# A change to a kernel

A Trainium2 kernel in raw Bass. Each change is traced through the code before it is run; then its result is given, and at the end why.

## The inputs

The reference program's inputs, by name, type and shape:

~~~text
x: float32 [1, 128, 256]
ctx_1024: float32 [1, 12544, 256]
mask_SxS2_ik0: int32 [128, 12544]
mask_BxSxS2_ff0: float32 [1, 128, 12544]
L0_xattn_W: float32 [256, 512]
L0_xattn_b: float32 [256]
L0_attn_ln_g: float32 [256]
L0_attn_ln_b: float32 [256]
L0_attn_W_qkv: float32 [256, 768]
L0_attn_b_qkv: float32 [768]
L0_attn_W_gate: float32 [256, 256]
L0_attn_b_gate: float32 [256]
L0_attn_W_proj: float32 [256, 256]
L0_attn_b_proj: float32 [256]
L0_ffn_Wg: float32 [8, 256]
L0_ffn_W1: float32 [8, 704, 256]
L0_ffn_W2: float32 [8, 704, 256]
L0_ffn_W3: float32 [8, 256, 704]
L1_xattn_w_sim: float32 [768]
L1_xattn_b_sim: float32 [1]
L1_xattn_W_qv: float32 [1024, 256]
L1_xattn_b_qv: float32 [256]
L1_attn_Wk: float32 [256, 256]
L1_attn_Wq: float32 [256, 256]
L1_attn_Wv: float32 [256, 256]
L1_attn_Wu: float32 [256, 256]
L1_attn_kln_w: float32 [16]
L1_attn_kln_b: float32 [16]
L1_attn_qln_w: float32 [16]
L1_attn_qln_b: float32 [16]
L1_ffn_ln_gamma: float32 [256]
L1_ffn_ln_beta: float32 [256]
L1_ffn_fc1_q: int32 [256, 1024]
L1_ffn_fc1_scales: float32 [2, 1024]
L1_ffn_fc1_bias: float32 [1024]
L1_ffn_fc2_q: int32 [1024, 256]
L1_ffn_fc2_scales: float32 [8, 256]
L1_ffn_fc2_bias: float32 [256]
L2_xattn_Wq: float32 [256, 256]
L2_xattn_bq: float32 [256]
L2_xattn_Wk: float32 [256, 256]
L2_xattn_bk: float32 [256]
L2_xattn_Wv: float32 [256, 256]
L2_xattn_bv: float32 [256]
L2_xattn_Wo: float32 [256, 256]
L2_xattn_bo: float32 [256]
L2_attn_Wq: float32 [256, 256]
L2_attn_Wk: float32 [256, 256]
L2_attn_Wv: float32 [256, 256]
L2_attn_Wo: float32 [256, 256]
L2_ffn_gate_w: float32 [8, 256]
L2_ffn_expert_bias: float32 [8]
L2_ffn_w_up: float32 [8, 1024, 256]
L2_ffn_w_down: float32 [8, 256, 1024]
L3_xattn_Wq: float32 [256, 256]
L3_xattn_Wk: float32 [256, 256]
L3_xattn_Wv: float32 [256, 256]
L3_xattn_Wo: float32 [256, 256]
L3_attn_q: float32 [256]
L3_attn_k: float32 [256]
L3_attn_log_decay: float32 [16]
L3_attn_norm_weight: float32 [256]
L3_attn_o_w: float32 [256, 256]
L3_ffn_gate_w: float32 [8, 256]
L3_ffn_wi_gate: float32 [8, 1024, 256]
L3_ffn_wi_up: float32 [8, 1024, 256]
L3_ffn_wo: float32 [8, 256, 1024]
~~~

## The kernel

This version passes the check below. Parts that the changes do not touch are left out, as marked.

~~~python
from contextlib import ExitStack
import numpy as np
import concourse.bass as bass
import concourse.mybir as mybir
F32 = mybir.dt.float32
F32R = mybir.dt.float32r
I32 = mybir.dt.int32
ALU = mybir.AluOpType
ACT = mybir.ActivationFunctionType
X = mybir.AxisListType.X
P = 128
D = 256
# ... lines 13 to 61 left out
    for layer in layers:
        add(layer, **(NORM if layer != "L3a" else {"dve": ["var", "xn"], "pool": ["rstd"]}))
        if layer == "L0x":
            add(layer, dve=["mean"], pe=["out"])
        elif layer == "L0a":
            add(layer, **NORM2)
            add(layer, pe=["gate_ps", "qkv_ps", "qkT_ps", "A", "num_ps", "out"],
                dve=["g", "qk", "qpar", *[f"AT{b}" for b in range(4)], "oT"], act=["sig"])
        elif layer == "L2a":
            add(layer, pe=["qkv_ps", "qkT_ps", "A", "num_ps", "out"],
                dve=["neg", "qk", "qpar", *[f"AT{b}" for b in range(4)], "oT"], act=["elu"])
        elif layer == "L1a":
            add(layer, pe=["qkv_ps", "qkT_ps", "S", *[f"turned{b}" for b in range(4)], "num_ps", "out"],
                dve=["var2", "qk", "qpar", *[f"sm{b}" for b in range(4)], "oT", "w"],
                act=["std2", "p0", "p1", "pT0", "p2", "pT1", "p3", "pT2", "pT3"])
        elif layer == "L3a":
            add(layer, pe=["oT_ps", "sum_ps", "out"], dve=["oT", "sq", "var2"], pool=["rstd2"])
        elif layer == "L1x":
            add(layer, dve=["A", "AT", "fold", "m", "max", "gmax", "bat", "f2", "total", "f0", "f1", "f1T"],
                pe=["AT_ps", "fold_ps", "m_ps", "hc_ps", "f2T_ps", "total_ps", "f0T_ps", "f1T_ps", "out"],
                pool=["gmax"], act=["bat", "f2T", "f0T"])
        elif layer == "L1f":
            add(layer, **NORM2)
            add(layer, pe=["z_ps0", "z_ps1", "yT_ps0", "yT_ps1", "out"], dve=["z0", "z1", "yT0"],
                act=["y0", "y1", "yT1"])
        elif layer in ("L2x", "L3x"):
            add(layer, pe=["q_ps", "qT_ps"], dve=["q", "q4"])
            if layer == "L3x":
                add(layer, dve=["ln", "decays"], act=[f"decay{n}" for n in range(NP)])
            add(layer, **TAIL)
        elif layer == "L0f":
            add(layer, pe=["logit"], dve=["weights"])
        elif layer == "L2f":
            add(layer, pe=["logit"], dve=["abs", "logit", "weights", "onep", "var3"], act=["prob", "e", "ln1p"],
                pool=["rstd3"])
        elif layer == "L3f":
            add(layer, pe=["logit", "pos", "tokens", "back"], dve=["logit", "onehot", "slots", "tokens", "weighted"],
                act=["prob", "tokens", "back"])
        add(layer, dve=["end"])
    return lists
TB = CH // P
PAIRS = NC * NP
KEY_UNITS = CH // (HC // 2)
VALUE_UNITS = TB // 2
TURNS = 2 * TB // 4
HR = P // 2
KEY_COPIES = 4
EARLY = 1
DECAYS_AT = 3 * NP
KEPT = {"L2x": [4, 0, 2, 2, 7, 2, 7], "L3x": [0] * 7}
DIRECT = {"L2x": 1, "L3x": 3}
LATE = [(0, 2), (0, 3), (6, 5), (6, 6)]
KEY_STEPS = [(hf, nb) for hf in range(KD) for nb in range(KEY_UNITS)]
VALUE_STEPS = {"L2x": {0: 2, 2: 3, 3: 4, 4: 5, 6: 6}, "L3x": {j: j for j in range(VALUE_UNITS)}}
RING = 3
# ... lines 117 to 124 stand in the diff
        self.kept = KEPT[layer]
        self.values = range(self.kept[0] + DIRECT[layer], VALUE_UNITS)
        units = [("K", 0, 0, nb) for nb in range(KEY_UNITS)] + [("V", 0, b) for b in self.values]
        units += [("K", 0, 1, nb) for nb in range(KEY_UNITS)]
        for m in range(PAIRS):
            at = 2 if self.values_of(m) else 3
            units += [("T", m, g) for g in range(at)] + [self.values_of(m)] + [("T", m, g) for g in range(at, TURNS)]
            if quad_turned(m) is not None:
                units.append(("O", quad_turned(m)))
            units.append(self.keys_of(m))
        units.append(("O", PAIRS // QUAD - 1))
        self.units = [u for u in units if u]
        self.at = {u: i for i, u in enumerate(self.units)}
# ... lines 138 to 144 stand in the diff
            return None
        return ("V", c + 1, self.steps[j])
    def keys_of(self, m):
# ... lines 148 to 154 stand in the diff
SPOTS = [u for u in HELD if u not in LATE]
FIRST_OUT = PASSING + AFTER[0:5]
HELD_AT = 4480
IN_ARENA = (NK - HELD_AT) // (2 * D)
IN_MASK = (CH - KD * D) // (2 * D)
IN_WIDE = 2
WIDE_AT = 3 * 4352
assert len(SPOTS) <= IN_ARENA + IN_MASK + IN_WIDE + 1
PLANS = {layer: Plan(layer) for layer in VALUE_STEPS}
def build(nc, a, layers=LAYERS):
    ctx = ExitStack()
    with ctx:
        def sb(name, shape, dt=F32):
            return ctx.enter_context(nc.sbuf_tensor(name, shape, dt))
        def sem(name):
            return ctx.enter_context(nc.semaphore(name))
        S4 = ctx.enter_context(nc.psum_tensor("S4", [P, 4, BANK], F32))
        T2 = ctx.enter_context(nc.psum_tensor("T2", [P, 2, BANK], F32))
        O2 = ctx.enter_context(nc.psum_tensor("O2", [P, 2, BANK], F32))
        S4f = S4[:, :, :].rearrange("p b n -> p (b n)")
        x = sb("x", [P, D])
        xn = sb("xn", [P, D])
        x2 = sb("x2", [P, D])
        xT = sb("xT", [P, KD, P])
        x2T = sb("x2T", [P, KD, P])
        consts = sb("consts", [P, sum(CONSTS.values())])
        slots = [max(sum(PACKS[n].values()) for n in LAYERS[i::2]) for i in range(2)]
        decays_at = sum(PACKS["L3a"][n] for n in ("proj", "log_decay", "norm"))
        assert decays_at + H * P <= slots[0]
        packs = [sb(f"packs{i}", [P, slots[i]]) for i in range(2)]
        packs1_used = max(sum(PACKS[n].values()) for n in ("L2a", "L3x", "L3f"))
        assert packs1_used + CH <= slots[1]
        arena_at = nc.sbuf_base
        arena = sb("arena", [P, NK])
        ctx_in = sb("ctx_in", [P, 2, KD, HC])
        sc = sb("sc", [P, 3, CH])
        pT_at = nc.sbuf_base
        pT2 = sb("pT", [P, 2 * CH])
        pT = pT2[:, 0:4 * BANK].rearrange("p (b n) -> p b n", b=4)
        o_sb = sb("o_sb", [P, BANK])
        mask_bias = sb("mask_bias", [P, CH])
        wide_at = nc.sbuf_base
        wide = sb("wide", [P, NP * CH])
        fb = wide[:, 0:2 * 3 * KD * 1024].rearrange("p (b n) -> p b n", b=2)
        work_at = nc.sbuf_base
        work = sb("work", [P, 1536])
        small = sb("small", [P, 512])
        q_par = [pT2[:, i * D:(i + 1) * D].rearrange("p (k n) -> p k n", k=KD) for i in range(2)]
        early_wv = mask_bias[:, 0:KD * D].rearrange("p (k n) -> p k n", k=KD)
        vv = arena[:, KD * CH:KD * CH + 2 * TB * D].rearrange("p (b t d) -> p b t d", b=2, t=TB)
        at = KD * CH + 2 * TB * D
        mask_in = arena[:, at:at + CH]
        assert at + CH <= NK
        keys_hl = nc.alloc_sbuf_tensor_at("keys_hl", [P, 2, CH], F32R, offset=arena_at)
        keys4 = nc.alloc_sbuf_tensor_at("keys4", [P, NP, CH], F32R, offset=wide_at)
# ... lines 210 to 257 left out
        at = 0
# ... lines 259 to 314 left out
        for layer in layers:
# ... lines 316 to 319 left out
            elif layer == "L1x":
                sems(layer, "ctx_in0", "ctx_in1", "ctx_in2", "ctx_in3", "s_ready", "s_taken", "p_ready", "nat_in0", "nat_in1", "nat_in2", "nat_in3", "moved", "lowered", "t_ready", "t_dve", "t_act",
                     "pv_ready")
            elif layer in ("L2x", "L3x"):
                sems(layer, "ctx_in0", "ctx_in1", "mask_in", "mask_taken", "up_taken", "keys_in00", "keys_in01",
                     "keys_in10", "keys_in11", "s_ready", "s_taken", "p_ready", "t_ready", "t_dve", "t_act", "pv_done", "o_taken",
# ... lines 326 to 329 left out
            elif layer == "L3f":
                sems(layer, *[f"{n}_in{b}" for n in ("up", "down") for b in range(4)], "g_ready", "act_done", "h_ready",
                     "t_ready", "t_dve", "t_act", "y_ready", "y_taken")
            elif layer in FF:
                sems(layer, *[f"{n}_in{b}" for n in ("up", "down") for b in range(HELD_BUFFERS[layer])], "g_ready",
                     "act_done", "h_ready", "t_act", "y_ready", "y_taken")
# ... lines 336 to 353 left out
        def _(sp):
# ... lines 355 to 402 left out
            for i, layer in enumerate(layers):
# ... lines 404 to 456 left out
                elif layer in ("L2x", "L3x"):
# ... lines 458 to 481 left out
                    def load_keys(c, hf, half):
                        sp.wait_ge(s["t_dve"], plan.emptied(("K", c, hf, 2 * half + 1)))
# ... lines 484 to 595 left out
        def _(pe):
# ... lines 597 to 697 left out
                done("pe", transposes(T2[:, 1], x2, KD), f"{layer}.x2T_ps")
            def tail(layer, wait):
                if layer == "L2x":
                    early("L3x", 0, S4[:, 0])
                else:
                    warm(S4[:, 0], wait)
                need(pe, "dve", f"{layer}.o")
                done("pe", transposes(T2[:, 1], x2, KD), f"{layer}.oT_ps")
                need(pe, "dve", f"{layer}.oT")
                done("pe", product(O2[:, 0, 0:D], oT, pk(layer, "proj", KD)), f"{layer}.out")
            def qkv(layer, src, wait):
                w = pk(layer, "qkv", KD)
                if layer == "L2a":
                    pe.wait_ge(L["L3x"]["early_taken"], 1)
                elif layer == "L0a":
                    pe.wait_ge(L["L0x"]["after_taken"], 3)
                product(S4[:, 0], src, w[:, :, 0:2 * D])
                done("pe", product(S4[:, 1, 0:D], src, w[:, :, 2 * D:3 * D]), f"{layer}.qkv_ps")
                if layer == "L0a":
                    after(3, T2[:, 1])
                    after(4, O2[:, 1])
                    after(5, S4[:, 3], 2)
                if layer == "L1a":
                    for b, bank in enumerate((T2[:, 1], O2[:, 0], O2[:, 1], T2[:, 1])):
                        early("L2x", b, bank, max(b - 2, 0))
                elif layer == "L2a":
                    early("L3x", 2, T2[:, 1])
                warm(S4[:, 2], wait)
                need(pe, "dve", f"{layer}.qk")
                done("pe", transposes(T2[:, 0], work, 2 * KD), f"{layer}.qkT_ps")
            def heads_products(layer, stage):
                for k in range(KD):
                    for odd in range(2):
                        for g in range(4):
                            own, s = slice(32 * g, 32 * g + 32), 2 * k + odd
                            kT, qT = halfT[own, k, :], q_par[odd][own, k, :]
                            last = mm(by_slot[:, s, g, :], *((qT, kT) if stage == "S" else (kT, qT)), start=True, stop=True)
                done("pe", last, f"{layer}.{stage}")
            def outputs(k, weights):
                for rows, of in ((0, v_par), (D, [ones16[:, 0:2 * DH], ones16[:, DH:3 * DH]])):
                    for odd in range(2):
                        for g in range(4):
                            at = k * P + 32 * g if rows == 0 else 0
                            last = mm(O2[32 * g:32 * g + 32, 1, rows + k * P:rows + (k + 1) * P],
                                      of[odd][:, at:at + 32], weights[:, 2 * k + odd, g, :],
                                      start=(odd == 0), stop=(odd == 1))
                return last
            def project(layer):
                need(pe, "dve", f"{layer}.oT")
                done("pe", product(O2[:, 0, 0:D], oT, pk(layer, "proj", KD)), f"{layer}.out")
            def cross(layer):
                s = L[layer]
                plan = PLANS[layer]
                wq, wk, wv = (pk(layer, n, KD) for n in ("wq", "wk", "wv"))
# ... lines 752 to 758 stand in the diff
                    bank_free(u)
                    for k in range(KD):
                        last = mm(ring(plan, u)[:, 0:HC // 2], wk[:, k, hf * P:(hf + 1) * P],
                                  ctx_in[:, nb // 2, k, (nb % 2) * (HC // 2):(nb % 2 + 1) * (HC // 2)],
                                  start=(k == 0), stop=(k == KD - 1))
                    last.then_inc(s["t_ready"], 1)
                def value_unit(c, b):
                    u = ("V", c, b)
                    pe.wait_ge(s[f"ctx_in{(2 * b + 1) // (TB // 2)}"], 16 * (c + 1))
                    bank_free(u)
                    for t in (2 * b, 2 * b + 1):
                        half, at = divmod(t, TB // 2)
                        for k in range(KD):
                            last = mm(ring(plan, u)[:, (t % 2) * D:(t % 2 + 1) * D], ctx_in[:, half, k, at * P:(at + 1) * P],
                                      wv[:, k, :], start=(k == 0), stop=(k == KD - 1))
                    last.then_inc(s["t_ready"], 1)
                def scores(m, half):
                    c, j = divmod(m, NP)
                    if j % (NP // 2) == 0:
                        pe.wait_ge(s[f"keys_in{j // (NP // 2)}{half}"], KEY_COPIES * 16 * (c + 1))
                    if m or half:
                        pe.wait_ge(s["s_taken"], 4 * m + 2 * half)
                    for n0, n1 in ((0, BANK), (BANK, HC)):
                        for i in range(2):
                            own = slice(HR * i, HR * (i + 1))
                            last = mm(S4f[:, i * 2 * BANK + n0:i * 2 * BANK + n1], q4[own, j, :],
                                      keys4[own, j, half * HC + n0:half * HC + n1], start=True, stop=True)
                    last.then_inc(s["s_ready"], 1)
                def turn(m, g):
                    u = ("T", m, g)
                    if g == 0:
                        pe.wait_ge(s["p_ready"], 2 * m + 1)
                    if 4 * g < TB <= 4 * g + 3:
                        pe.wait_ge(s["p_ready"], 2 * m + 2)
                    bank_free(u)
                    for t in range(4):
                        i, b = divmod(4 * g + t, TB)
                        last = nc.tensor.transpose(ring(plan, u)[:, t * P:(t + 1) * P],
                                                   weights_of(2 * m + i)[:, b * P:(b + 1) * P], ident)
                    last.then_inc(s["t_ready"], 1)
                def multiply(m):
                    c, j = divmod(m, NP)
                    if j == 0:
                        if c == EARLY:
                            pe.wait_ge(s["early_taken"], VALUE_UNITS)
                        else:
                            if plan.kept[c]:
                                pe.wait_ge(s["held_in"], 16 * sum(1 for k in plan.kept[0:c + 1] if k))
                            if plan.kept[c] < VALUE_UNITS:
                                pe.wait_ge(s["t_act"], plan.emptied(("V", c, VALUE_UNITS - 1)))
                    if m % QUAD == 0 and m:
# ... lines 810 to 819 stand in the diff
                            last = mm(O2[32 * g:32 * g + 32, 1, at:at + P], vv[:, c % 2, b, j * 32:(j + 1) * 32],
                                      pT2[:, t * P:(t + 1) * P], start=(n == 0), stop=(n == TB // 2 - 1))
                    last.then_inc(s["pv_done"], 1)
                def turn_quad(quad):
                    u = ("O", quad)
                    pe.wait_ge(s["o_taken"], quad + 1)
                    bank_free(u)
                    transposes(ring(plan, u), o_sb, 4).then_inc(s["t_ready"], 1)
                need(pe, "dve", f"{layer}.xT")
                for nb in range(KEY_UNITS):
                    key_unit(0, 0, nb)
                done("pe", product(O2[:, 1, 0:D], xT, wq), f"{layer}.q_ps")
                need(pe, "dve", f"{layer}.q")
                for half in range(2):
                    last = transposes(S4[:, half], work[:, BANK * (half + 1):BANK * (half + 2)], 4)
                done("pe", last, f"{layer}.qT_ps")
                for b in plan.values:
                    value_unit(0, b)
                need(pe, "dve", f"{layer}.q4")
                for half in range(2):
                    scores(0, half)
# ... lines 841 to 851 stand in the diff
                            scores(m + 1, 0)
                        turn(m, 1)
                    for g in range(2, 6):
                        turn(m, g)
                    if m + 1 < PAIRS:
                        scores(m + 1, 1)
                    turn(m, TURNS - 1)
                    if quad_turned(m) is not None:
                        turn_quad(quad_turned(m))
                    if plan.keys_of(m):
                        key_unit(*plan.keys_of(m)[1:])
                    multiply(m)
                turn_quad(PAIRS // QUAD - 1)
                tail(layer, 11)
            def dispatched(layer):
                s = L[layer]
                F = FF[layer]
                warm(S4[:, 0], 14)
                need(pe, "dve", f"{layer}.onehot")
                mm(O2[:, 1, 0:E], C["causal"], one0, start=True, stop=True)
                done("pe", mm(O2[:, 1, E:2 * E], C["causal"], one1, start=True, stop=True), f"{layer}.pos")
                warm(S4[:, 0], 10)
                need(pe, "dve", f"{layer}.slots")
                for k in range(KD):
                    last = mm(T2[:, k], xn[:, k * P:(k + 1) * P], place, start=True, stop=True)
                done("pe", last, f"{layer}.tokens")
                def up(p):
                    for j in range(2):
                        for i in range(2):
                            pe.wait_ge(s[f"up_in{(2 * p + i) % 4}"], 16 * (p // 2 + 1))
                        for n in range(2):
                            for k in range(KD):
                                for i in range(2):
                                    w = expert_up((2 * p + i) % 4).rearrange("p (j k n) -> p j k n", j=2, k=KD)
                                    at = (2 * p + i) * SLOTS
                                    last = mm(S4[i * SLOTS:(i + 1) * SLOTS, 2 * j + n], tokensT[:, k, at:at + SLOTS],
                                              w[:, j, k, n * BANK:(n + 1) * BANK], start=(k == 0), stop=(k == KD - 1))
                        last.then_inc(s["g_ready"], 1)
                def turn(p):
                    pe.wait_ge(s["h_ready"], p + 1)
                    for j in range(2):
                        transposes(T2[:, j], hid[:, j * BANK:(j + 1) * BANK], 4).then_inc(s["t_ready"], 1)
                def down(p):
                    for i in range(2):
                        pe.wait_ge(s[f"down_in{(2 * p + i) % 4}"], 16 * (p // 2 + 1))
                    pe.wait_ge(s["t_dve"], p + 1)
                    pe.wait_ge(s["t_act"], p + 1)
                    for t in range(E):
                        for i in range(2):
                            w = expert_down((2 * p + i) % 4).rearrange("p (t n) -> p t n", t=E)
                            last = mm(O2[i * SLOTS:(i + 1) * SLOTS, 0, 0:D], hidT[:, t, i * SLOTS:(i + 1) * SLOTS],
                                      w[:, t, :], start=(t == 0), stop=(t == E - 1))
                    last.then_inc(s["y_ready"], 1)
                def scatter(p):
                    pe.wait_ge(s["y_taken"], p + 1)
# ... lines 907 to 954 left out
            def dense(layer):
# ... lines 956 to 965 left out
                def down(e):
# ... lines 967 to 969 left out
                    pe.wait_ge(s["t_act"], e + 1)
# ... lines 971 to 1170 left out
        def _(act):
            def cross(layer):
                s = L[layer]
                plan = PLANS[layer]
                bias = pk(layer, "bk") if layer == "L2x" else None
                def key_unit(c, hf, nb):
                    u = ("K", c, hf, nb)
                    act.wait_ge(s["t_ready"], plan.at[u] + 1)
                    if nb % 2 == 0 and hf:
                        act.wait_ge(s[f"keys_in0{nb // 2}"], KEY_COPIES * 16 * (c + 1))
                    elif nb % 2 == 0 and c:
                        act.wait_ge(s[f"keys_in1{nb // 2}"], KEY_COPIES * 16 * c)
                    dst = keys_hl[:, 0, nb * (HC // 2):(nb + 1) * (HC // 2)]
                    src = ring(plan, u)[:, 0:HC // 2]
                    if bias is None:
                        ins = nc.scalar.activation(dst, src, ACT.Copy)
                    else:
                        ins = nc.scalar.activation(dst, src, ACT.Identity, bias=bias[:, hf:hf + 1])
                    ins.then_inc(s["up_taken"], 1)
                def value_unit(c, b):
                    u = ("V", c, b)
                    act.wait_ge(s["t_ready"], plan.at[u] + 1)
                    if c >= 2:
                        act.wait_ge(s["pv_done"], NP * (c - 1))
                    nc.scalar.activation(vv[:, c % 2, 2 * b:2 * b + 2, :].rearrange("p t n -> p (t n)"), ring(plan, u),
                                         ACT.Copy).then_inc(s["t_act"], 1)
                def take_turned(m, g):
                    u = ("T", m, g)
                    act.wait_ge(s["t_ready"], plan.at[u] + 1)
                    if m:
                        act.wait_ge(s["pv_done"], m)
                    nc.scalar.activation(pT2[:, g * BANK:(g + 1) * BANK], ring(plan, u), ACT.Copy).then_inc(s["t_act"], 1)
                def take_quad(quad):
                    act.wait_ge(s["pv_done"], QUAD * (quad + 1))
                    if quad:
                        act.wait_ge(s["t_ready"], plan.at["O", quad - 1] + 1)
                    nc.scalar.activation(o_sb[:, :], O2[:, 1, :], ACT.Copy).then_inc(s["o_taken"], 1)
                def soften(n):
                    c, h = divmod(n, H)
                    act.wait_ge(s["s_taken"], 4 * (n // 2) + 3 + n % 2)
                    nc.scalar.activation(weights_of(n), weights_of(n), ACT.Exp, bias=n_best[c % 2][:, h:h + 1],
                                         scale=-1.0, accum_out=l_new[c % 2][:, h:h + 1]).then_inc(s["p_ready"], 1)
                def decay(n):
                    if 1 <= n <= NP:
                        need(act, "dve", f"{layer}.ln")
                        for h in range(2 * n - 2, 2 * n):
                            last = nc.scalar.activation(decays[:, h, :], C["steps"], ACT.Exp, scale=lam[:, h:h + 1])
                        done("act", last, f"{layer}.decay{n - 1}")
                if bias is not None:
                    packed(act, layer)
                for nb in range(KEY_UNITS):
                    key_unit(0, 0, nb)
                for b in plan.values:
                    value_unit(0, b)
                for n in range(2):
                    for nb in (2 * n, 2 * n + 1):
# ... lines 1227 to 1232 stand in the diff
                    if quad_turned(m) is not None:
                        take_quad(quad_turned(m))
                    if plan.values_of(m):
# ... lines 1236 to 1242 stand in the diff
                        key_unit(*plan.keys_of(m)[1:])
                    if m + 1 < PAIRS:
                        soften(2 * m + 3)
                    if m % NP == NP - 2:
                        act.wait_ge(s["delta"], m // NP + 1)
                        nc.scalar.activation(alpha, alpha, ACT.Exp).then_inc(s["alpha"], 1)
                    if layer == "L3x" and m >= DECAYS_AT:
                        decay(m - DECAYS_AT)
                take_quad(PAIRS // QUAD - 1)
            def dispatched(layer):
                s = L[layer]
                need(act, "pe", f"{layer}.tokens")
                done("act", nc.scalar.activation(tokensT[:, 1], T2[:, 1], ACT.Copy), f"{layer}.tokens")
                for p in range(E // 2):
                    act.wait_ge(s["g_ready"], 2 * p + 1)
                    nc.scalar.activation(gated.rearrange("p (i n) -> p i n", i=2), S4[:, 0:2], ACT.Silu) \
                        .then_inc(s["act_done"], 1)
                    if p == 0:
                        need(act, "pe", f"{layer}.back")
                        done("act", nc.scalar.activation(backT, T2[:, 0], ACT.Copy), f"{layer}.back")
                    act.wait_ge(s["t_ready"], 2 * p + 2)
                    nc.scalar.activation(hidT[:, 4:8, :].rearrange("p t n -> p (t n)"), T2[:, 1], ACT.Copy) \
                        .then_inc(s["t_act"], 1)
            def gated_dense(layer):
                s = L[layer]
                for e in range(E):
                    act.wait_ge(s["g_ready"], 2 * e + 1)
                    if e:
                        act.wait_ge(s["h_ready"], e)
                    nc.scalar.activation(gated[:, 0:5 * P], S4f[:, 0:5 * P], ACT.Silu)
                    nc.scalar.activation(gated[0:HR, 5 * P:6 * P], S4f[0:HR, 5 * P:6 * P], ACT.Silu)
                    nc.scalar.activation(gated[0:HR, 6 * P:7 * P], S4f[HR:P, 5 * P:6 * P], ACT.Copy) \
                        .then_inc(s["act_done"], 1)
            def dense(layer):
                s = L[layer]
                for e in range(E):
                    b = e % 2
                    act.wait_ge(s["g_ready"], e + 1)
                    if e >= 2:
                        act.wait_ge(s["y_ready"], e - 1)
                    nc.scalar.activation(arena[:, b * 1024:(b + 1) * 1024].rearrange("p (i n) -> p i n", i=2),
                                         S4[:, 2 * b:2 * b + 2], ACT.Gelu).then_inc(s["t_act"], 1)
                need(act, "dve", f"{layer}.onep")
                done("act", nc.scalar.activation(head_b[:, 0:H], head_a[:, 0:H], ACT.Ln), f"{layer}.ln1p")
            def take_early(of, b, bank):
                s = L[of]
                act.wait_ge(s["early_ready"], b + 1)
                nc.scalar.activation(vv[:, EARLY % 2, 2 * b:2 * b + 2, :].rearrange("p t n -> p (t n)"), bank,
                                     ACT.Copy).then_inc(s["early_taken"], 1)
            def take_after(n, bank):
                act.wait_ge(L["L0x"]["after_ready"], n + 1)
                nc.scalar.activation(held(AFTER[n]), bank, ACT.Copy).then_inc(L["L0x"]["after_taken"], 1)
            for layer in layers:
                if layer == "L0x":
                    s = L[layer]
# ... lines 1298 to 1324 left out
                elif layer == "L1a":
# ... lines 1326 to 1335 left out
                    def take_turned(b):
                        need(act, "pe", f"{layer}.turned{b}")
                        done("act", nc.scalar.activation(matsT[:, b * BANK:(b + 1) * BANK], turned_in(b), ACT.Copy),
                             f"{layer}.pT{b}")
                    soft(0)
                    for b in range(1, 4):
                        soft(b)
                        take_turned(b - 1)
                    take_turned(3)
# ... lines 1345 to 1410 left out
        def _(dve):
# ... lines 1412 to 1476 left out
            def divide(layer, least):
                need(dve, "pe", f"{layer}.num_ps")
                denT_ps = O2[:, 1, D:2 * D].rearrange("p (k n) -> p k n", k=KD)
                if least is None:
# ... lines 1481 to 1498 left out
                link(V.tensor_tensor(eye_a, eye_a, C["before"], ALU.mult))
# ... lines 1500 to 1502 left out
            def softmax_gate(layer, bias):
                need(dve, "pe", f"{layer}.logit")
                if bias is None:
# ... lines 1506 to 1572 left out
            def cross(layer):
# ... lines 1574 to 1587 left out
                def take_turned(m, g):
                    u = ("T", m, g)
                    dve.wait_ge(s["t_ready"], plan.at[u] + 1)
                    if m:
                        dve.wait_ge(s["pv_done"], m)
                    V.tensor_copy(pT2[:, g * BANK:(g + 1) * BANK], ring(plan, u)).then_inc(s["t_dve"], 1)
# ... lines 1594 to 1602 left out
                def take_scores(n, i):
                    c, h = divmod(n, H)
                    m = n // 2
                    dve.wait_ge(s["s_ready"], 2 * m + i + 1)
                    if h == 0 and i == 0:
                        dve.wait_ge(s["mask_taken"], c + 1)
                    if i:
                        dve.wait_ge(s["s_taken"], 4 * m + n % 2 + 1)
                    elif m >= 2:
                        dve.wait_ge(s["t_ready"], plan.at["T", m - 2, TURNS - 1] + 1)
                    before, after = (n_half, n_best[c % 2]) if i else (n_best[1 - c % 2], n_half)
                    V.tensor_tensor_reduce(
                        weights_of(n)[:, i * HC:(i + 1) * HC], S4f[:, n % 2 * 2 * BANK:n % 2 * 2 * BANK + HC],
                        mask_of(c)[:, i * HC:(i + 1) * HC], 1.0, before[:, h:h + 1],
                        ALU.add, ALU.min, after[:, h:h + 1]).then_inc(s["s_taken"], 1)
# ... lines 1618 to 1623 left out
                def add_up(c):
                    acc3 = acc.rearrange("p (h d) -> p h d", h=H)
                    V.tensor_tensor(acc3, acc3, bcast(alpha, DH), ALU.mult).then_inc(s["acc_taken"], 1)
                    dve.wait_ge(s["acc_taken"], c + 1)
                    dve.wait_ge(s["t_dve"], plan.emptied(("O", 2 * c + 1)))
                    V.tensor_tensor(acc, acc, oc, ALU.add).then_inc(s["finished"], 1)
                    dve.wait_ge(s["finished"], 3 * c + 3)
                def decay(n):
                    if n == 0:
                        packed(dve, "L3a")
                        need(dve, "act", "L2f.ln1p")
                        done("dve", V.tensor_tensor(lam, lam, head_b[:, 0:H], ALU.subtract), f"{layer}.ln")
                        link(V.tensor_tensor(x2[:, :], pk("L3a", "q"), pk("L3a", "k"), ALU.mult))
                        link(V.tensor_reduce(vsum[:, 0:H], x2[:, :].rearrange("p (h d) -> p h d", h=H), X, ALU.add))
                    elif n == 1:
                        V.memset(evens, 0.0)
                        V.memset(odds, 0.0)
                        for k in range(KD):
                            w = pk("L3a", "proj", KD)[:, k, :]
                            V.tensor_scalar(w, w, pk("L3a", "norm")[:, k:k + 1], None, ALU.mult)
                    elif n < NP + 2:
                        need(dve, "act", f"{layer}.decay{n - 2}")
                        for h in range(2 * n - 4, 2 * n - 2):
                            last = V.scalar_tensor_tensor(decays[:, h, :], decays[:, h, :], vsum[:, h:h + 1], C["causal"],
                                                          ALU.mult, ALU.mult)
                        if n == NP + 1:
                            done("dve", last, f"{layer}.decays")
                for nb in range(KEY_UNITS):
                    key_unit(0, 0, nb)
                need(dve, "pe", f"{layer}.q_ps")
                rep4 = work[:, BANK:3 * BANK].rearrange("p (h d r) -> p h d r", r=4, d=DH)
                q_ps = O2[:, 1, 0:D]
                if layer == "L2x":
                    link(V.tensor_tensor(x2[:, :], q_ps, pk(layer, "bq"), ALU.add))
                    q_ps = x2[:, :]
                done("dve", V.tensor_scalar(rep4, q_ps.rearrange("p (h d) -> p h d", d=DH).unsqueeze(3)
                                            .to_broadcast([P, H, DH, 4]), -DH ** -0.5, None, ALU.mult), f"{layer}.q")
                V.memset(n_best[1], BIG)
                V.memset(acc, 0.0)
                link(V.memset(l_sum, 0.0))
                need(dve, "pe", f"{layer}.qT_ps")
                qT = S4f[:, 0:NP * P]
                q_up = pT2[:, 0:NP * P]
                q4f = q4[:, :, :].rearrange("p j n -> p (j n)")
                link(V.tensor_copy(q4f, qT))
                link(V.tensor_scalar(q_up, q4f.bitcast(F32), C["part"][:, 0:1], None, ALU.mult))
                done("dve", V.scalar_tensor_tensor(q4f, qT, C["part"][:, 1:2], q_up, ALU.mult, ALU.add), f"{layer}.q4")
                for i in range(2):
                    for n in range(2):
                        take_scores(n, i)
                    for nb in (2 * i, 2 * i + 1):
                        key_unit(0, 1, nb)
                for m in range(PAIRS):
                    c, j = divmod(m, NP)
                    if plan.values_of(m):
# ... lines 1679 to 1684 stand in the diff
                            for n in range(2):
                                take_scores(2 * m + 2 + n, 0)
# ... lines 1687 to 1692 stand in the diff
                        take_scores(2 * m + 3, 1)
                    if plan.keys_of(m):
                        key_unit(*plan.keys_of(m)[1:])
                    if j == NP - 2:
                        dve.wait_ge(s["s_taken"], 4 * (m + 2))
                        V.tensor_tensor(alpha, n_best[c % 2], n_best[1 - c % 2], ALU.subtract).then_inc(s["delta"], 1)
                    if c and j == 0:
                        sum_up(c - 1)
                        add_up(c - 1)
                    if layer == "L3x" and m >= DECAYS_AT:
                        decay(m - DECAYS_AT)
                take_quad(PAIRS // QUAD - 1)
                sum_up(NC - 1)
                add_up(NC - 1)
                link(V.reciprocal(l_sum, l_sum))
                ins = V.tensor_tensor(x2[:, :].rearrange("p (h d) -> p h d", h=H),
                                      acc.rearrange("p (h d) -> p h d", h=H), bcast(l_sum, DH), ALU.mult)
                if layer == "L2x":
                    link(ins)
                    ins = V.tensor_tensor(x2[:, :], x2[:, :], pk(layer, "bv"), ALU.add)
                done("dve", ins, f"{layer}.o")
                tail(layer)
            dve.wait_ge(x_in, 16)
            dve.wait_ge(consts_in, 16)
            for layer in layers:
                norm(layer)
                packed(dve, layer)
                if layer == "L0x":
                    s = L[layer]
                    bufs = [ctx_in[:, :, :, :].rearrange("p h k n -> p (h k n)"),
                            sc[:, 0:2, :].rearrange("p a n -> p (a n)"), arena[:, 0:KD * CH]]
                    def take_held(c):
                        for u, of in enumerate(PASSING):
                            if of[0] == c:
                                dve.wait_ge(s["held_ready"], u + 1)
                                V.tensor_copy(held(of), S4[:, u % 4]).then_inc(s["held_taken"], 1)
                    for c in range(NC):
                        dve.wait_ge(s[f"first_in{c % 3}"], 16 * (c // 3 + 1))
                        V.tensor_reduce(parts4[:, c, 0], bufs[c % 3].rearrange("p (h k n) -> p h k n", h=2, k=KD)[:, 0],
                                        X, ALU.add).then_inc(s["first_summed"], 1)
                        if c:
                            take_held(c - 1)
                    dve.wait_ge(s["first_summed"], NC)
                    dve.wait_ge(s["second_summed"], KD * NC)
                    link(V.tensor_reduce(mean, parts4.rearrange("p c h k -> p k (c h)"), X, ALU.add))
                    link(V.tensor_scalar(mean, mean, 1.0 / NK, None, ALU.mult))
                    done("dve", V.tensor_copy(x2T[:, :, :], bcast(mean, P)), f"{layer}.mean")
                    take_held(NC - 1)
                    packed(dve, layer)
                    residual(layer, "out", O2[:, 0, 0:D])
                elif layer == "L0a":
                    norm2(layer)
                    need(dve, "pe", f"{layer}.gate_ps")
                    done("dve", V.tensor_tensor(x2[:, :], O2[:, 0, 0:D], pk(layer, "b_gate"), ALU.add), f"{layer}.g")
                    prepare()
                    need(dve, "pe", f"{layer}.qkv_ps")
                    qk = work[:, 0:2 * D]
# ... lines 1750 to 1986 left out
def layout(i):
# ... lines 1988 to 1990 left out
    out = {
# ... lines 1992 to 2001 left out
        "pack_L0x": pack(blocks(L0W[:, :D].T), blocks(L0W[:, D:].T), *rows(i["L0_xattn_b"])),
# ... lines 2003 to 2005 left out
        "pack_L0f": pack(blocks(i["L0_ffn_Wg"].T)),
        "pack_L1x": pack(blocks(i["L1_xattn_W_qv"]),
                         *rows(i["L1_xattn_w_sim"], i["L1_xattn_b_sim"], i["L1_xattn_b_qv"])),
        "pack_L1a": pack(blocks(np.concatenate([i["L1_attn_Wq"].T, i["L1_attn_Wk"].T, i["L1_attn_Wv"].T], axis=1)),
                         blocks(i["L1_attn_Wu"].T),
# ... lines 2011 to 2013 left out
        "pack_L2x": pack(blocks(i["L2_xattn_Wq"].T), blocks(i["L2_xattn_Wk"].T[:, turned]),
                         *[blocks(i[f"L2_xattn_W{n}"].T) for n in "vo"], *rows(i["L2_xattn_bq"]),
                         i["L2_xattn_bk"][turned].reshape(KD, P).T, *rows(i["L2_xattn_bv"], i["L2_xattn_bo"])),
        "pack_L2a": pack(blocks(np.concatenate([i[f"L2_attn_W{n}"].T for n in "qkv"], axis=1)),
                         blocks(i["L2_attn_Wo"].T)),
        "pack_L2f": pack(blocks(i["L2_ffn_gate_w"].T), *rows(i["L2_ffn_expert_bias"])),
        "pack_L3x": pack(blocks(i["L3_xattn_Wq"]), blocks(i["L3_xattn_Wk"][:, turned]),
                         *[blocks(i[f"L3_xattn_W{n}"]) for n in "vo"]),
        "pack_L3a": pack(blocks(i["L3_attn_o_w"].T), *rows(i["L3_attn_log_decay"]),
                         i["L3_attn_norm_weight"].reshape(KD, P).T, *rows(i["L3_attn_q"], i["L3_attn_k"])),
        "pack_L3f": pack(blocks(i["L3_ffn_gate_w"].T)),
# ... lines 2025 to 2050 left out
~~~

## The check

Each version is built for the chip and then run in the instruction-level simulator with its race detector on. The run must end, and the outputs must be finite and agree with the reference within bounds. A version can fail by a data race, a semaphore race, a deadlock, NaN or inf, wrong values, a read of memory that it has not written, or a refusal by the build. The simulator fills memory that was never written with NaN and refuses most reads of bytes that still belong to an earlier tile.

## Change 1, to the kernel above

~~~diff
--- before.py
+++ after.py
@@ -117,8 +117,6 @@
 QUAD = 4
 def quad_turned(m):
     return m // QUAD - 1 if m >= QUAD and m % QUAD == 0 else None
-def emptied_by(u):
-    return "act" if u[0] == "V" or u[0] == "T" and u[2] not in (0, 4) else "dve"
 class Plan:
     def __init__(self, layer):
         self.steps = VALUE_STEPS[layer]
@@ -138,7 +136,15 @@
         self.counts = {e: [0] for e in ("act", "dve")}
         for u in self.units:
             for e in self.counts:
-                self.counts[e].append(self.counts[e][-1] + (emptied_by(u) == e))
+                self.counts[e].append(self.counts[e][-1] + (self.emptied_by(u) == e))
+    def scores_first(self, m):
+        return bool(self.keys_of(m)) or self.values_of(m) is not None
+    def dve_banks(self, m):
+        return (4, 6) if self.scores_first(m) and not self.values_of(m) else (0, 4)
+    def emptied_by(self, u):
+        if u[0] == "T":
+            return "dve" if u[2] in self.dve_banks(u[1]) else "act"
+        return "act" if u[0] == "V" else "dve"
     def values_of(self, m):
         c, j = divmod(m, NP)
         if c + 1 in (EARLY, NC) or j not in self.steps or self.steps[j] < self.kept[c + 1]:
@@ -148,7 +154,7 @@
         c, j = divmod(m, NP)
         return ("K", c + 1, *KEY_STEPS[j]) if c + 1 < NC else None
     def emptied(self, u):
-        return self.counts[emptied_by(u)][self.at[u] + 1]
+        return self.counts[self.emptied_by(u)][self.at[u] + 1]
 HELD = [(c, b) for c in range(NC) for b in range(KEPT["L2x"][c])]
 PASSING = [(c, b) for c, b in HELD if b < 2]
 AFTER = [(c, b) for c, b in HELD if b >= 2 and (c, b) not in LATE]
@@ -752,7 +758,7 @@
                 def bank_free(u):
                     if plan.at[u] >= RING:
                         v = plan.units[plan.at[u] - RING]
-                        pe.wait_ge(s[f"t_{emptied_by(v)}"], plan.emptied(v))
+                        pe.wait_ge(s[f"t_{plan.emptied_by(v)}"], plan.emptied(v))
                 def key_unit(c, hf, nb):
                     u = ("K", c, hf, nb)
                     pe.wait_ge(s[f"ctx_in{nb // 2}"], 16 * (c + 1))
@@ -810,10 +816,11 @@
                         pe.wait_ge(s["o_taken"], m // QUAD)
                     pe.wait_ge(s["t_dve"], plan.emptied(("T", m, 4)))
                     pe.wait_ge(s["t_act"], plan.emptied(("T", m, TURNS - 2)))
+                    last_bank = s[f"t_{plan.emptied_by(('T', m, TURNS - 1))}"]
                     at = m % QUAD * P
                     for n in range(TB // 2):
                         if TB + 2 * n + 1 >= 4 * (TURNS - 1) and TB + 2 * n - 1 < 4 * (TURNS - 1):
-                            pe.wait_ge(s["t_act"], plan.emptied(("T", m, TURNS - 1)))
+                            pe.wait_ge(last_bank, plan.emptied(("T", m, TURNS - 1)))
                         for g in range(4):
                             i, b = g // 2, 2 * n + g % 2
                             t = i * TB + b
@@ -841,11 +848,12 @@
                     for nb in (2 * half, 2 * half + 1):
                         key_unit(0, 1, nb)
                 for m in range(PAIRS):
-                    if plan.values_of(m):
+                    if plan.scores_first(m):
                         scores(m + 1, 0)
                         turn(m, 0)
                         turn(m, 1)
-                        value_unit(*plan.values_of(m)[1:])
+                        if plan.values_of(m):
+                            value_unit(*plan.values_of(m)[1:])
                     else:
                         turn(m, 0)
                         if m + 1 < PAIRS:
@@ -1227,6 +1235,8 @@
                         key_unit(0, 1, nb)
                     soften(n)
                 for m in range(PAIRS):
+                    if 0 not in plan.dve_banks(m):
+                        take_turned(m, 0)
                     take_turned(m, 1)
                     if not plan.values_of(m):
                         take_turned(m, 2)
@@ -1236,7 +1246,8 @@
                         value_unit(*plan.values_of(m)[1:])
                         take_turned(m, 2)
                     for g in (3, 5, 6):
-                        take_turned(m, g)
+                        if g not in plan.dve_banks(m):
+                            take_turned(m, g)
                     if m + 1 < PAIRS:
                         soften(2 * m + 2)
                     if plan.keys_of(m):
@@ -1679,6 +1690,9 @@
                         take_scores(2 * m + 2, 0)
                         take_turned(m, 0)
                         take_scores(2 * m + 3, 0)
+                    elif plan.scores_first(m):
+                        for n in range(2):
+                            take_scores(2 * m + 2 + n, 0)
                     else:
                         take_turned(m, 0)
                         if m + 1 < PAIRS:
@@ -1687,6 +1701,8 @@
                     take_turned(m, 4)
                     if m + 1 < PAIRS:
                         take_scores(2 * m + 2, 1)
+                    if 6 in plan.dve_banks(m):
+                        take_turned(m, 6)
                     if quad_turned(m) is not None:
                         take_quad(quad_turned(m))
                     if m + 1 < PAIRS:
~~~

### Trace

1. Hunks in order.
 - The global `emptied_by` goes.
 - `Plan` gains `scores_first`, `dve_banks` and a method `emptied_by`; `counts` and `emptied` use it. These set the thresholds on `t_dve` and `t_act`.
 - `bank_free` (PE) uses the method.
 - `multiply` picks `t_dve` or `t_act` for the last turned bank.
 - The PE loop issues `scores(m + 1, 0)` before `turn(m, 0)` whenever `scores_first`.
 - ACT takes turned bank 0 if DVE does not, and skips DVE's banks among 3, 5, 6.
 - DVE gets a branch with two `take_scores` and no bank 0, then takes bank 6 after `take_scores(2*m+2, 1)`.

2. Shapes. The ACT loop `(3, 5, 6)` and `TURNS = 2 * TB // 4` give TURNS 7 and TB 14, so CH 1792, HC 896, VALUE_UNITS 7. `KEPT` has 7 entries, so NC 7. `KEY_STEPS` has 8 entries indexed by j, so NP 8 and PAIRS 56. `pT2` has 3584 columns, exactly 7 banks' worth of 512.

3. Does `emptied_by` run in `__init__` before its inputs exist? It calls `keys_of` and `values_of`, which need `self.steps` and `self.kept`; both are set before `self.units` is built. For c = 6, `c + 1 in (EARLY, NC)` returns before `kept[7]` is indexed. The name resolves, and the f-string's nested quotes differ.

4. Which pairs change? For m < 48, `keys_of` is a tuple, so `scores_first` is true. With a value unit the banks stay (0, 4); without one they are (4, 6). For m from 48 to 55 `scores_first` is false and the banks are (0, 4). All of chunk 0 changes (c + 1 = EARLY), as do j = 7, the L2x steps without values, and chunks whose next chunk is fully kept.

5. The counts hold only if each engine empties its units in unit order. A pair without values has units T0, T1, T2, T3, T4, T5, T6, [O], K.
 - ACT: T0 (new), T1, T2, then 3 and 5. Ascending.
 - DVE: T4, T6, `take_quad` for O, then `key_unit`. Ascending.
 - With values the units are T0, T1, V, T2..T6; ACT takes 1, V, 2, 3, 5, 6 and DVE takes 0, 4, [O], K, as before.
 - For m ≥ 48, ACT takes 1, 2, 3, 5, 6 and DVE takes 0, 4, [O].
 PE's unit order is T0, T1, [V], T2..T6, [O], [K] in every branch. The indices agree with `plan.at`.

6. Does `multiply` cover all seven parts of `pT2`? For (4, 6) it waits for T4 on `t_dve`, and for T5 on `t_act`, which with ACT's in-order increments covers T0, T1, T2, T3. T6 is first read at t = 24, with i = 1, b = 10, n = 5. The condition needs 14 + 2n + 1 ≥ 24 and 14 + 2n - 1 < 24, so n = 5 only, and at n = 4 the highest t is 23, in bank 5. `last_bank` is awaited before the first read. For (0, 4), T4's count includes T0 and `last_bank` is `t_act`.

7. Could DVE write `pT2` bank 6 while PE's previous `multiply` reads it, or against ACT's write in an earlier pair? `take_turned` on DVE waits `pv_done` ≥ m, and `multiply(m-1)` had itself waited for the engine that wrote bank 6. That chain orders the WAW as well. The same holds for bank 0 moving to ACT.

8. At m = 0 there is no `pv_done` wait, and `q_up = pT2[:, 0:NP * P]` was written by DVE over banks 0 and 1. Does ACT's new write to bank 0 race with it? DVE reads `q_up` in the op that signals `q4`; PE does `need(pe, "dve", f"{layer}.q4")` before `scores(0, ...)` and long before `turn(0, 0)`, whose `t_ready` ACT awaits. Ordered through PE.

9. PSUM ring reuse in a changed pair. T3 waits for T0, now on `t_act`; T4, T5 and T6 wait for T1, T2, T3 on ACT. K waits for T4 on `t_dve` without an O; with O, O waits for T4 and K waits for T5. Next pair's T0 waits for T5 (no O), or for T6 on `t_dve` with O. Each uses `plan.emptied_by(v)` and its matching count, so no bank is rewritten under a reader.

10. Deadlock, m = 0. PE `scores(1, 0)` waits `s_taken` ≥ 4, given by four takes in DVE's prologue. DVE takes (2, 0) and (3, 0), raising it to 6; PE's turns 0 to 5 need `p_ready` 1 and 2 (both softens precede ACT's loop) and ACT's T0..T2. `scores(1, 1)` needs 6: met before DVE reaches T4. DVE takes T4, then (2, 1), which needs `scores(1, 1)`, then T6, which PE issues straight after and which needs only ACT's T3. ACT's `soften(2)` needs `s_taken` 7, reached before T6. PE's K needs T4. DVE takes (3, 1), then its `key_unit`. `multiply(0)` gets T6 from DVE. No cycle.

11. m = 8, with a quad. For L3x it has values, unchanged; for L2x `kept[2]` is 2 and step 0 gives 2, so values too. Take m = 4: ACT's T0 waits `pv_done` ≥ 4, done by `multiply(3)`. `take_quad(0)` on ACT needs the same and raises `o_taken`; PE `turn_quad(0)` follows T6, and DVE takes T6 before the quad. `multiply(4)` waits `o_taken` 1. All arrive.

12. m = 7: `scores(8, 0)` waits `keys_in00` for chunk 1. Those key units, (0,0) and (0,1), ran at m = 0 and 1, so nothing from `turn(7, 0)` feeds it visibly. DVE's take of n = 16 waits `mask_taken` ≥ 2 before T4; the mask producer and the load bodies are left out. Chunk 0's mask reads all finished in iteration 6.

13. Do the earlier takes overwrite live weights? n = 2m + 2 waits `t_ready` past T6 of pair m - 1. S4 is protected by `s_taken` ≥ 4m + 4 in `scores`. `n_half` uses distinct columns for adjacent heads, and its second-half reader waits `s_taken` ≥ 4m + n%2 + 1. `n_best` from the previous chunk was covered long before.

14. Last pair, m = 55: order and banks are as before; `turn_quad` and both `take_quad` calls keep their counts. `add_up` waits on O's `t_dve` count, which now includes DVE's T6 takes through `counts`.

15. Semaphore races: `t_dve` is raised only by DVE, `t_act` only by ACT, in FIFO order; nothing clears them in the loop. Operand rules: a ScalarE or VectorE copy from a PSUM bank to fp32 SBUF is legal, and both engines already do it for other g.

16. Weighing: no fault was found. The riskiest new access is DVE's write of `pT2` bank 6 with PE's read of it; `pe.wait_ge(last_bank, plan.emptied(("T", m, TURNS - 1)))` and `dve.wait_ge(s["pv_done"], m)` close both sides. The remaining doubt is an omitted wait by SP or Pool that assumes the old owner. The forecast is a pass.

Verdict before the run: it passes the check (chance of passing: 90 in 100).

### Result

The version passed the check. It also gave the right result on a Trainium2 chip.

## Why change 1 passed

A near version failed with a data race:

~~~text
RaceCondition: Single-core race (core 0)
READ(pT) without proper synchronization with prior op WRITE(pT) which is DVE instruction #329, but this READ is only synchronized with DVE instructions through #328.
Prior Instruction I-15996 : DVE TensorCopy wait:S[L2x_pv_done]>=4 out=[dt.float32@pT_set+3072:[[3584, 128], [1, 512]]] in=[dt.float32@T2_set:[[1024, 128], [1, 512]]]  update:S[L2x_t_dve]++1
Current Instruction I-2384 :  PE Matmult out=[dt.float32@O2_set+66048:[[1024, 32], [1, 128]]] in=[dt.float32@pT_set+3072:[[3584, 128], [1, 128]], dt.float32@arena_set+6272:[[12544, 128], [1, 32]]] start_tensor_calc=False stop_tensor_calc=False tile_size=(128, 32) tile_position=(0, 64) 
~~~

From that version to this one:

~~~diff
--- before.py
+++ after.py
@@ -1702,8 +1702,8 @@
                     if m + 1 < PAIRS:
                         take_scores(2 * m + 2, 1)
+                    if 6 in plan.dve_banks(m):
+                        take_turned(m, 6)
                     if quad_turned(m) is not None:
                         take_quad(quad_turned(m))
-                    if 6 in plan.dve_banks(m):
-                        take_turned(m, 6)
                     if m + 1 < PAIRS:
                         take_scores(2 * m + 3, 1)
~~~

In a pair with a key unit but no value unit, the change moves turned bank 6 from ACT to DVE and bank 0 from DVE to ACT. Each threshold is a running count over `self.units`, so a wait names the right copy only if DVE raises `t_dve` in unit order. This rule comes from the code.

The easiest place to break it is a pair that also turns a quad. There the units run T4, T5, T6, O, K, and DVE owns T4, T6, O and K. `take_turned(m, 6)` stands before `take_quad(quad_turned(m))`, so the increment that meets `pe.wait_ge(last_bank, plan.emptied(("T", m, TURNS - 1)))` is bank 6's own.

The near version put the quad first. With T4 at count k-1, the quad's increment brought `t_dve` to k, T6's threshold, while the bank 6 copy came one later. The message shows this: the write at pT+3072 (6 × 512) is DVE #329, and the PE read is synchronised only through #328, likely the quad's. `L2x_pv_done>=4` gives m = 4. The read's tile position 64 is g = 2, so t = 24, and its arena offset 6272 = 3584 + 10 × 256 + 4 × 32 agrees with b = 10, j = 4.

`last_bank` also picks the right semaphore, and `dve.wait_ge(s["pv_done"], m)` keeps the write behind the previous pair's reads.

The trace in hindsight. The forecast was right. Step 5 decided it: "The counts hold only if each engine empties its units in unit order", with DVE listed as T4, T6, then `take_quad`. Step 11 checked that order at m = 4, the pair in the near version's message. Step 6's first read of bank 6, at t = 24 and n = 5, recounts correctly and agrees with the message. 

Step 12 rested in part on the left-out mask producer and load bodies. Step 13 on the left-out `weights_of`, and steps 5 and 11 on the unprinted body of DVE's `take_quad`. The pass settles, for the simulator, the doubt in step 16 about an omitted wait that assumes the old owner; the correct run on a chip is separate evidence.

To carry over. When a copy moves to another engine and waits use counts computed from a planned unit order, list that engine's increments in program order and compare them with the plan, especially in the iterations that add an optional unit such as the quad.
